# A change to a kernel

A Trainium2 kernel in raw Bass. Each change is traced through the code before it is run; then its result is given, and at the end why.

## The inputs

From the reference program:

~~~python
kernel_name = 'mk_conv_preact_d4_conv_nhwc32_r2_df3bb2'
~~~

The reference program's inputs, by name, type and shape:

~~~text
x: float32 [32, 32, 32, 32]
L0_conv_weight: float32 [1, 32, 32, 32, 32, 9]
L0_conv_bias_p: float32 [1, 32, 32, 32]
L0_conv_gamma: float32 [32]
L0_conv_beta: float32 [32]
L1_conv_weights: float32 [32, 32, 32, 32, 3, 3]
L2_conv_weight: float32 [1, 32, 32, 32, 32, 9]
L2_conv_bias_p: float32 [1, 32, 32, 32]
L2_conv_gamma: float32 [32]
L2_conv_beta: float32 [32]
L3_conv_weight: float32 [32, 32, 560, 32]
L3_conv_idx_a: int32 [496]
L3_conv_idx_b: int32 [496]
~~~

## The kernel

This version passes the check below. Parts that the changes do not touch are left out, as marked.

~~~python
from contextlib import ExitStack
import concourse.bass as bass
from concourse import mybir
F32 = mybir.dt.float32
F16 = mybir.dt.float16
BF16 = mybir.dt.bfloat16
I32 = mybir.dt.int32
ALU = mybir.AluOpType
ACT = mybir.ActivationFunctionType
X = mybir.AxisListType.X
P = 128
B = C = H = W = 32
G = 4
V = 32 // G
TAPS = 3
STATE = V * W * B
BLOCK = W * B
BLOCKS = 8
PIECES = 4
COLS = W // PIECES
CHUNKS = BLOCKS * PIECES
KINDS = 3
REACH = TAPS * C
CHUNK = KINDS * COLS * REACH
PIECE = COLS * B
ABS_DVE = 2048
SLOTS = 8
FIRST_SLOT = (0, 0, 4)
FRONT = 8
XSLOTS = 4
GN_COUNT = C * H * 2
BN_COUNT = B * H * W
GN_EPS = 1e-5
BN_EPS = 1e-5
HALF_SCALE = 1024.0
MASKS = 2
PAIRS = W * (W - 1) // 2
FEATS = 2 * W + PAIRS
PT = 4
TILED = PT * P
SQUARES = TILED - PAIRS
C4 = 4
NK = V * C // C4
POS = G * C4
FCOL = POS * B
PART = C * B
KPART = C // C4
GROUP = 4
NGROUP = NK // GROUP
WSLOTS = 4
WSTEP = PT * POS * W
HALF = GROUP // 2
GT = GROUP * PT
GCOLS = GROUP * C4 * B
OWN = HALF * C4 * W
ASLOTS = 2
BSLOTS = 4
FSLOTS = 8
LSLOTS = 3
TILES = NK * PT
def build(nc, x, w_conv, bias, gamma_beta, w_pairs, w_own, mats, sel_rows, sel_index, out):
    ctx = ExitStack()
    with ctx:
        def sb(name, shape, dt):
            return ctx.enter_context(nc.sbuf_tensor(name, shape, dt))
        def sem(name):
            return ctx.enter_context(nc.semaphore(name))
        def sems(name, n):
            return [sem(f"{name}{i}") for i in range(n)]
        state_a = sb("state_a", [P, STATE + BLOCK], F32)
        state_b = sb("state_b", [P, STATE + BLOCK], F32)
# ... lines 72 to 75 left out
        nothing = sb("nothing", [P, PIECE], F32)[:, :]
# ... lines 77 to 79 left out
        mats_sb = sb("mats_sb", [P, 5, P], F32)
        same_half, everywhere, same_channel, same_pair, identity = (mats_sb[:, n, :] for n in range(5))
        stats = sb("stats", [P, 6, 512], F32)
        red = stats[:, 0:2, :]
        mean, rstd, tmp_a, tmp_b = (stats[:, n, :] for n in range(2, 6))
        MB = BLOCKS * B
        sums = stats[:, 0:2, :].rearrange("p s n -> p (s n)")
        sums_sq = state_a[:, STATE:STATE + BLOCK]
        abs_sums = sb("abs_sums", [P, 2 * CHUNKS], F32)
        row_sums = sb("row_sums", [P, BLOCKS * W], F32)
        square_sums = sb("square_sums", [P, 2 * BLOCKS], F32)
        abs_sum = sb("abs_sum", [P, 1], F32)
        sc = sb("sc", [P, 32], F32)
# ... lines 93 to 98 left out
        sq_row = as_f32[:, 3 * CHUNK // 2:3 * CHUNK // 2 + BLOCK].rearrange("p (h n) -> p h n", h=2)
# ... lines 100 to 102 left out
        first = SLOTS // 2 * CHUNK
# ... lines 104 to 106 left out
        first = 4 * OWN + 2 * GCOLS
# ... lines 108 to 113 left out
        BESIDE = (FSLOTS + LSLOTS) * FCOL
        xn = state_b[:, BESIDE:BESIDE + 2 * PART].rearrange("p (s n) -> p s n", s=2)
        psum = ctx.enter_context(nc.psum_tensor("psum", [P, 8, 512], F32))
        x_in = sems("x_in", BLOCKS)
        consts_in = sem("consts_in")
        mats_in = sem("mats_in")
# ... lines 120 to 131 left out
        centred = sem("centred")
        xn_made = sem("xn_made")
        hi_made = sem("hi_made")
        front_made = sem("front_made")
        norm_made = sems("norm_made", 3)
        squares = sems("squares", 4)
        gn_red = sems("gn_red", 4)
        gn_acc = sems("gn_acc", 4)
        gn_sums = sems("gn_sums", 4)
        gn_ready = sems("gn_ready", 4)
        row_squared = sem("row_squared")
        row_summed = sem("row_summed")
        state_done = sems("state_done", 3)
# ... lines 145 to 152 left out
        masks_made = sems("masks_made", 2)
        masked = sems("masked", 2)
# ... lines 155 to 158 left out
        dve_chain = sem("dve_chain")
# ... lines 160 to 179 left out
        def blk(t, m):
            return t[:, m * BLOCK:(m + 1) * BLOCK]
        def rows_of(t, e):
            return t[:, e * 512:(e + 1) * 512]
        def normed(layer, m, j):
            aux = states[layer][1]
            first = (m + 1) * BLOCK + j * PIECE
            return aux[:, first:first + PIECE]
        def at(e):
            return (e % 2, e // 2) if e < FRONT else divmod(e, PIECES)
        def order(m, j):
            return 2 * j + m if m < 2 else PIECES * m + j
        def needed(n):
            m, j = divmod(n, PIECES)
            return order(min(m + 1, BLOCKS - 1), j)
        def slot(layer, n):
            return (n + FIRST_SLOT[layer]) % (PIECES if layer == 1 else SLOTS)
        def loads(layer, n):
            if layer == 0:
                return n // SLOTS + 1
            if layer == 1:
                return CHUNKS // SLOTS + n // PIECES + 1
            early = CHUNKS // SLOTS + (CHUNKS // PIECES if slot(2, n) < PIECES else 0)
            return early + n // SLOTS + 1
        def wait_normed(eng, layer, e):
            if layer == 1 and e < FRONT:
                eng.wait_ge(front_made, FRONT + e + 1)
            else:
                eng.wait_ge(norm_made[layer], e + 1 - (FRONT if layer == 1 else 0))
        def normalise(eng, layer, e):
            m, j = at(e)
            st = states[layer][0]
            old = st[:, m * BLOCK + j * PIECE:m * BLOCK + (j + 1) * PIECE]
            new = normed(layer, m, j) if layer == 1 else xn_ring[:, e % XSLOTS, :]
            if layer < 2:
                old, new = (t.rearrange("p (s b) -> p s b", b=B) for t in (old, new))
                m_op, r_op = (t[:, m * B:(m + 1) * B].unsqueeze(1).to_broadcast([P, COLS, B]) for t in (mean, rstd))
            else:
                old, new = (t.rearrange("p (q t b) -> p q t b", t=2, b=B) for t in (old, new))
                m_op, r_op = (t[:, j * PIECE // 2:(j + 1) * PIECE // 2].rearrange("p (q b) -> p q b", b=B)
                              .unsqueeze(2).to_broadcast([P, COLS // 2, 2, B]) for t in (mean, rstd))
            return (lambda: eng.tensor_tensor(new, old, m_op, ALU.subtract)), (lambda: eng.tensor_tensor(new, new, r_op, ALU.mult))
        def halves(layer, e):
            m, j = at(e)
            return normed(layer, m, j).bitcast(F16).rearrange("p (k n) -> p k n", k=2)
        @block.sync
        def _(sp):
            def load_weights(layer, n):
                s = slot(layer, n)
                sp.dma_start(wring[:, s, :], w_conv[layer][n]).then_inc(w_in[s], 16)
            def load_pairs(k):
                sp.dma_start(wpairs[:, k % WSLOTS, :], w_pairs[k]).then_inc(pairs_in[k % WSLOTS], 16)
            def load_own(grp, half):
                sp.dma_start(own_w[:, half, :, :], w_own[grp, half]).then_inc(own_in[half], 16)
            def signed(n):
                sp.wait_ge(signs_made, n + 1)
                sp.wait_ge(abs_made, n + 1)
            for m in range(BLOCKS):
                sp.dma_start(blk(state_a, m), blk(x, m)).then_inc(x_in[m], 16)
            sp.dma_start(mats_sb[:, :, :], mats).then_inc(mats_in, 16)
            for n in range(CHUNKS):
                if n >= SLOTS:
                    signed(n - SLOTS)
# ... lines 243 to 298 left out
        def _(pool):
            for dst, src in [(sel_i, sel_index), (row_id[:, :], sel_rows), (gb_sb[:, :], gamma_beta),
                             (bias_sb[0][:, :], bias[0]), (bias_sb[1][:, :], bias[1])]:
                pool.dma_start(dst, src).then_inc(consts_in, 16)
            pool.memset(nothing, 0.0).then_inc(nothing_set, 1)
            centre = [0]
            def xn_of(layer, e, made):
                if layer != 1:
                    pool.wait_ge(norm_made[layer], e - XSLOTS + 1)
                sub, mul = normalise(pool, layer, e)
                sub().then_inc(centred, 1)
                centre[0] += 1
                pool.wait_ge(centred, centre[0])
                mul().then_inc(made, 1)
            def low_half(layer, e):
                pool.wait_ge(hi_made, CHUNKS * (layer // 2) + e + 1)
                hv = halves(layer, e)
                pool.tensor_tensor(hv[:, 1, :], xn_ring[:, e % XSLOTS, :], hv[:, 0, :], ALU.subtract).then_inc(norm_made[layer], 1)
            def copy_near(layer, n):
                m, j = divmod(n, PIECES)
                wait_normed(pool, layer, order(m, j))
                if n >= PIECES:
                    pool.wait_ge(conv_done, CHUNKS * layer + n - PIECES + 1)
                dst, src = near[:, j, :], normed(layer, m, j)
                if layer != 1:
                    dst, src = dst.bitcast(F16), src.bitcast(F16)
                pool.tensor_copy(dst, src).then_inc(near_made, 1)
            for layer in range(3):
                pool.wait_ge(gn_ready[layer], 1)
                ready = 0
                for n in range(CHUNKS):
                    upto = min(CHUNKS, needed(n) + 3)
                    for e in range(ready, upto):
                        if e >= FRONT:
                            xn_of(layer, e, norm_made[1] if layer == 1 else xn_made)
                        if layer != 1 and e:
                            low_half(layer, e - 1)
                        if layer != 1 and e == CHUNKS - 1:
# ... lines 337 to 339 left out
            def copy_ring(k):
                if k % (2 * GROUP) == 0:
                    pool.wait_ge(parts_in[k // GROUP // 2], 16 * 4 * G)
                if k >= GROUP:
                    pool.wait_ge(gathered, (k - GROUP + 1) * PT)
                pool.tensor_copy(ring[:, k % GROUP, :].rearrange("p (g n) -> p g n", g=G),
                                 parts[:, k // KPART % 2, :, k % KPART * C4 * B:(k % KPART + 1) * C4 * B]).then_inc(ring_made, 1)
            def copy_own(grp):
                pool.wait_ge(part_made, grp // 2 + 1)
                if grp:
                    pool.wait_ge(own_used, 2 * grp)
                pool.tensor_copy(own_x, xn[:, grp // 2 % 2, grp % 2 * GCOLS:(grp % 2 + 1) * GCOLS]).then_inc(own_copied, 1)
            m_op, r_op = (t[:, 0:B].unsqueeze(1).to_broadcast([P, C, B]) for t in (mean, rstd))
            def normalise_part(i):
                if i >= 2:
                    pool.wait_ge(squared, 2 * (i - 1))
                    pool.wait_ge(hi_split, i - 1)
                    pool.wait_ge(lo_split, i - 1)
                    pool.wait_ge(own_copied, 2 * (i - 1))
                dst, src = (t.rearrange("p (c b) -> p c b", b=B) for t in (xn[:, i % 2, :], state_a[:, i * PART:(i + 1) * PART]))
                pool.tensor_tensor(dst, src, m_op, ALU.subtract).then_inc(part_centred, 1)
                pool.wait_ge(part_centred, i)
                pool.tensor_tensor(dst, dst, r_op, ALU.mult).then_inc(part_made, 1)
# ... lines 363 to 372 left out
        CONSTS = 16 * 5
        @block.scalar
        def _(act):
            def take_root(out, inv, nth):
                act.wait_ge(inverse, nth)
                act.activation(out, inv, ACT.Sqrt).then_inc(root, 1)
            def square(layer):
                st, aux = states[layer]
                for m in range(BLOCKS):
                    if layer == 0:
                        act.wait_ge(x_in[m], 16)
                    else:
                        act.wait_ge(state_done[0], m + 1)
                    act.activation(blk(aux, m), blk(st, m), ACT.Square).then_inc(squares[layer], 1)
            def sign_of(layer, n):
                done = CHUNKS * (layer // 2) + n
                act.wait_ge(w_in[slot(layer, n)], 16 * loads(layer, n))
                if done:
                    act.wait_ge(signs_made, done)
                act.activation(unused[:, :], wring[:, slot(layer, n), ABS_DVE:], ACT.Abs, accum_out=abs_sums[:, CHUNKS + n:CHUNKS + n + 1])
                act.activation(signs[:, n % PIECES, :], wring[:, slot(layer, n), :], ACT.Sign).then_inc(signs_made, 1)
            def high_half(layer, e):
                if e < FRONT:
                    act.wait_ge(front_made, FRONT * layer + e + 1)
                else:
                    act.wait_ge(xn_made, (CHUNKS - FRONT) * (layer // 2) + e - FRONT + 1)
                act.activation(halves(layer, e)[:, 0, :], xn_ring[:, e % XSLOTS, :], ACT.Copy).then_inc(hi_made, 1)
            def load_beyond(layer, n):
                m, j = divmod(n, PIECES)
                wait_normed(act, layer, needed(n))
                for quad, other in ((0, m + 1), (G - 1, m - 1)):
                    q = slice(quad * C, (quad + 1) * C)
                    src = normed(layer, other, j)[q, :] if 0 <= other < BLOCKS else nothing[q, :]
                    act.dma_start(beyond[q, j, :], src).then_inc(beyond_in[j], 16)
            def used(layer, n):
                if n >= PIECES:
                    act.wait_ge(conv_done, CHUNKS * layer + n - PIECES + 1)
            def square_half(layer, e):
                m = layer // 2
                if e or m:
                    act.wait_ge(rows_squared, 2 * BLOCKS * m + e)
                act.wait_ge(bank_free[e % 2], 1 + BLOCKS * layer + e // 2 + 1)
                act.activation(sq_out, rows_of(states[layer][1], e), ACT.Square,
                               accum_out=square_sums[:, e:e + 1]).then_inc(rows_squared, 1)
            def square_row(e):
                act.wait_ge(bank_free[e % 2], 1 + BLOCKS + e // 2 + 1)
                if e >= 2:
                    act.wait_ge(row_summed, e - 1)
                act.activation(sq_row[:, e % 2, :], rows_of(state_b, e), ACT.Square).then_inc(row_squared, 1)
            act.wait_ge(nothing_set, 1)
            for layer in range(3):
# ... lines 424 to 429 left out
                if layer == 2:
                    act.wait_ge(conv_done, CHUNKS * 2)
                    act.wait_ge(row_summed, 2 * BLOCKS)
                if layer != 1:
                    for n in range(2):
                        sign_of(layer, n)
                width = MB if layer < 2 else 512
                take_root(rstd[:, 0:width], tmp_a[:, 0:width], (1, 3, 4)[layer])
                if layer == 1:
                    for n in range(CHUNKS):
                        m, j = divmod(n, PIECES)
# ... lines 441 to 444 left out
                                       [:, 2 * j:2 * j + 2, PIECES * m:PIECES * (m + 1), :], ACT.Copy).then_inc(rest_made, 1)
                        if n > PIECES and j in (1, 2):
                            square_row(2 * (m - 1) + j - 1)
                    for e in range(2 * BLOCKS - 2, 2 * BLOCKS):
                        square_row(e)
                    continue
                m2 = layer // 2
                ready = 0
                for n in range(CHUNKS):
                    upto = min(CHUNKS, needed(n) + 3)
                    for e in range(ready, upto):
                        high_half(layer, e)
                    ready = max(ready, upto)
                    used(layer, n)
                    load_beyond(layer, n)
# ... lines 460 to 462 left out
                        square_half(layer, 2 * (n // PIECES - 1) + n % PIECES - 1)
                for e in range(2 * BLOCKS - 2, 2 * BLOCKS):
                    square_half(layer, e)
                take_root(sc[:, 11:12], sc[:, 15:16], (2, 0, 5)[layer])
                for m in range(BLOCKS):
                    act.wait_ge(bn_affine[m2], m + 1)
                    act.activation(blk(scratch, m), blk(scratch, m), ACT.Relu,
                                   accum_out=relu_sums[:, m:m + 1]).then_inc(relu_made[m2], 1)
                for m in range(MASKS, BLOCKS):
                    act.wait_ge(relu_made[m2], m + 1)
                    act.activation(blk(scratch, m), blk(scratch, m), ACT.Sign).then_inc(masks_made[m2], 1)
            for i in range(V):
                act.wait_ge(transposed, i + 1)
                act.activation(blk(state_b, i), blk(state_a, i), ACT.Square).then_inc(squares[3], 1)
            take_root(rstd[:, 0:B], tmp_a[:, 0:B], 6)
            def high(i):
                act.wait_ge(part_made, i + 1)
                if i >= 2:
                    act.wait_ge(parts_in[i - 2], 16 * 4 * G)
                act.activation(hi_lo[:, i % 2, 0, :], xn[:, i % 2, :], ACT.Copy, scale=HALF_SCALE).then_inc(hi_split, 1)
            def square_own(grp):
                act.wait_ge(part_made, grp // 2 + 1)
                if grp:
                    act.wait_ge(own_used, 2 * grp)
                act.activation(own_xsq, xn[:, grp // 2 % 2, grp % 2 * GCOLS:(grp % 2 + 1) * GCOLS],
                               ACT.Square).then_inc(squared, 1)
# ... lines 489 to 503 left out
        def _(dve):
            chain = [0]
            def link(ins):
                chain[0] += 1
                ins.then_inc(dve_chain, 1)
                dve.wait_ge(dve_chain, chain[0])
            def inverse_root(out, var, tmp, eps, nth):
                link(dve.tensor_scalar(var, var, eps, None, ALU.add))
                dve.reciprocal(tmp, var).then_inc(inverse, 1)
                dve.wait_ge(root, nth)
                link(dve.tensor_tensor(tmp, out, out, ALU.mult))
                link(dve.tensor_tensor(tmp, tmp, var, ALU.mult))
                link(dve.tensor_scalar(tmp, tmp, -0.5, 1.5, ALU.mult, ALU.add))
                link(dve.tensor_tensor(out, out, tmp, ALU.mult))
            dve.memset(sc[:, :], 0.0).then_inc(bank_free[0], 1)
            dve.memset(abs_sums[:, :], 0.0).then_inc(sums_cleared, 1)
            dve.memset(row_sums[:, 0:1], 0.0).then_inc(bank_free[1], 1)
            dve.memset(row_sums[:, 1:2], 0.0).then_inc(result_made, 2)
            dve.wait_ge(consts_in, CONSTS)
            dve.tensor_scalar(sel[:, :], sel_i, row_id[:, 0:1], None, ALU.is_equal).then_inc(sel_made, 1)
            def sum_rows(side, src, m, layer):
                dve.tensor_reduce(red[:, side, m * B:(m + 1) * B], blk(src, m).rearrange("p (h b) -> p b h", b=B), X,
                                  ALU.add).then_inc(gn_red[layer], 1)
            for layer in range(3):
                st, scratch = states[layer]
                if layer < 2:
                    for m in range(BLOCKS + 1):
                        if layer == 0 and m < BLOCKS:
                            dve.wait_ge(x_in[m], 16)
                            sum_rows(0, st, m, 0)
                        if m:
                            dve.wait_ge(squares[layer], m)
                            sum_rows(1, scratch, m - 1, layer)
                dve.wait_ge(gn_sums[layer], 1)
                width = MB if layer < 2 else 512
                total, total_sq = psum[:, 4, 0:width], psum[:, 5, 0:width]
                mn, rs, ta, tb = (t[:, 0:width] for t in (mean, rstd, tmp_a, tmp_b))
                link(dve.tensor_scalar(mn, total, 1.0 / GN_COUNT, None, ALU.mult))
                link(dve.tensor_tensor(ta, mn, mn, ALU.mult))
                link(dve.scalar_tensor_tensor(tb, total_sq, 1.0 / GN_COUNT, ta, ALU.mult, ALU.subtract))
                inverse_root(rs, tb, ta, GN_EPS, (1, 3, 4)[layer])
                dve.tensor_scalar(rs, rs, 1.0 if layer == 1 else HALF_SCALE, None, ALU.mult).then_inc(gn_ready[layer], 1)
                dve.wait_ge(gn_ready[layer], 1)
                for e in range(FRONT):
                    if layer != 1 and e >= XSLOTS:
                        dve.wait_ge(norm_made[layer], e - XSLOTS + 1)
                    sub, mul = normalise(dve, layer, e)
                    link(sub())
                    mul().then_inc(front_made, 1)
                if layer == 1:
                    link(dve.memset(sums, 0.0))
                    link(dve.memset(sums_sq, 0.0))
                    for e in range(2 * BLOCKS):
                        m, h = divmod(e, 2)
                        cols = slice(h * 512, (h + 1) * 512)
                        dve.wait_ge(conv_done, CHUNKS + PIECES * m + 3 + h)
                        dve.transpose(rows_of(scratch, e).rearrange("p (w b) -> p w b", b=B),
                                      psum[:, h, :].rearrange("p (w o) -> p w o", o=C)).then_inc(bank_free[h], 1)
                        dve.wait_ge(bank_free[h], 1 + BLOCKS + m + 1)
                        link(dve.tensor_tensor(sums[:, cols], sums[:, cols], rows_of(scratch, e), ALU.add))
                        dve.wait_ge(row_squared, e + 1)
                        dve.tensor_tensor(sums_sq[:, cols], sums_sq[:, cols], sq_row[:, h, :], ALU.add).then_inc(row_summed, 1)
                        dve.wait_ge(row_summed, e + 1)
                    continue
                m2 = layer // 2
# ... lines 569 to 572 left out
                def evacuate(e):
                    m, h = divmod(e, 2)
                    raw = rows_of(scratch, e).rearrange("p (w b) -> p w b", b=B)
                    dve.wait_ge(conv_done, CHUNKS * layer + PIECES * m + 3 + h)
                    dve.transpose(raw, psum[:, h, :].rearrange("p (w o) -> p w o", o=C)).then_inc(bank_free[h], 1)
                    dve.wait_ge(bank_free[h], 1 + BLOCKS * layer + m + 1)
                    dve.tensor_reduce(row_sums[:, e * 16:(e + 1) * 16], raw, X, ALU.add).then_inc(rows_summed, 1)
# ... lines 580 to 605 left out
                dve.scalar_tensor_tensor(sc[:, 3:4], sc[:, 24:25], sc[:, 0:1], sc[:, 23:24], ALU.mult,
                                         ALU.add).then_inc(bn_sums_in[m2], 1)
                dve.wait_ge(bn_sums[m2], 1)
                link(dve.tensor_scalar(sc[:, 6:8], psum[:, 4, 8:10], 1.0 / BN_COUNT, None, ALU.mult))
                link(dve.tensor_tensor(sc[:, 8:9], sc[:, 6:7], sc[:, 6:7], ALU.mult))
                link(dve.tensor_tensor(sc[:, 10:11], sc[:, 7:8], sc[:, 8:9], ALU.subtract))
                inverse_root(sc[:, 11:12], sc[:, 10:11], sc[:, 15:16], BN_EPS, 2 + 3 * m2)
                link(dve.tensor_tensor(sc[:, 4:5], sc[:, 11:12], gb_sb[:, 2 * m2:2 * m2 + 1], ALU.mult))
                link(dve.tensor_tensor(sc[:, 12:13], sc[:, 4:5], sc[:, 6:7], ALU.mult))
                link(dve.tensor_tensor(sc[:, 5:6], gb_sb[:, 2 * m2 + 1:2 * m2 + 2], sc[:, 12:13], ALU.subtract))
# ... lines 616 to 625 left out
                dve.wait_ge(relu_made[m2], BLOCKS)
                dve.tensor_reduce(sc[:, 13:14], relu_sums[:, :], X, ALU.add).then_inc(relu_red[m2], 1)
                dve.wait_ge(relu_total[m2], 1)
                link(dve.tensor_scalar(sc[:, 14:15], psum[:, 4, 24:25], 1.0 / (BN_COUNT * C), None, ALU.mult))
                for m in range(BLOCKS):
                    if m < MASKS:
                        dve.wait_ge(masked[m2], m + 1)
                    else:
                        dve.wait_ge(masks_made[m2], m - MASKS + 1)
                    dve.scalar_tensor_tensor(blk(st, m), blk(scratch, m), sc[:, 14:15], blk(st, m),
                                             ALU.mult, ALU.add).then_inc(state_done[layer], 1)
# ... lines 637 to 648 left out
            link(dve.tensor_scalar(mn, red[:, 0, 0:B], 1.0 / GN_COUNT, None, ALU.mult))
            link(dve.tensor_tensor(ta, mn, mn, ALU.mult))
            link(dve.scalar_tensor_tensor(tb, psum[:, 5, 0:B], 1.0 / GN_COUNT, ta, ALU.mult, ALU.subtract))
            inverse_root(rs, tb, ta, GN_EPS, 6)
            m_op, r_op = (t.unsqueeze(1).to_broadcast([P, C, B]) for t in (mn, rs))
            first, old = (t.rearrange("p (c b) -> p c b", b=B) for t in (xn[:, 0, :], state_a[:, 0:PART]))
            link(dve.tensor_tensor(first, old, m_op, ALU.subtract))
            dve.tensor_tensor(first, first, r_op, ALU.mult).then_inc(part_made, 1)
            def low(i):
                dve.wait_ge(part_made, i + 1)
                dve.wait_ge(hi_split, i + 1)
                dve.scalar_tensor_tensor(hi_lo[:, i % 2, 1, :], xn[:, i % 2, :], HALF_SCALE, hi_lo[:, i % 2, 0, :],
                                         ALU.mult, ALU.subtract).then_inc(lo_split, 1)
            def add_result(half):
                dve.wait_ge(mixed, (half + 1) * HALF * PT)
                cols = slice(half * HALF * C4 * B, (half + 1) * HALF * C4 * B)
                dve.tensor_tensor(state_a[:, cols], psum[:, 6 + half % 2, 0:HALF * C4 * B], state_a[:, cols], ALU.add
                                  ).then_inc(result_made, 1)
# ... lines 667 to 681 left out
        def _(pe):
            def conv(layer, it, j, started):
                binary = layer != 1
                pe.wait_ge(near_made, it * PIECES + (CHUNKS * layer + j + 1))
                pe.wait_ge(beyond_in[j], it * 32 + (32 * BLOCKS * layer + 32))
                if j < 2:
                    pe.wait_ge(bank_free[j], it + (BLOCKS * layer + 1))
                if binary:
                    pe.wait_ge(signs_made, it * PIECES + (CHUNKS * (layer // 2) + j + 1))
                    weights, here, there = signs, near.bitcast(F16), beyond.bitcast(F16)
                    here, there = (t.rearrange("p j (k s b) -> p j s k b", k=2, b=B) for t in (here, there))
                else:
                    pe.wait_ge(w_in[j], it * 16 + 16 * loads(1, j))
                    pe.wait_ge(rest_made, it * PIECES + (j + 1))
                    weights, here, there = wring, near, beyond
                    here, there = (t.rearrange("p j (s k b) -> p j s k b", k=1, b=B) for t in (here, there))
                pe.sem_inc(piece_begun, 1)
                weights = weights.rearrange("p n (l s r) -> p n l s r", l=KINDS, s=COLS)
                pairs = [(2, 0, 2, here), (0, 0, 2, here), (1, 2, 2, here), (2, 2, 2, here)]
                singles = [(0, 3, 1, there), (0, 2, 1, here), (1, 1, 1, here), (1, 0, 1, there)]
                for tiles in (pairs, singles):
                    for s in range(COLS):
                        col = j * COLS + s
                        lo, hi = max(col - 1, 0), min(col + 2, W)
                        spans = [(a, b) for a, b in ((lo, min(hi, W // 2)), (max(lo, W // 2), hi)) if a < b]
                        for k in range(2 if binary else 1):
                            for a, b in spans:
                                bank = a // (W // 2)
                                for g, (kind, quad, count, acts) in enumerate(tiles):
                                    q = slice(quad * C, (quad + count) * C)
                                    last = pe.matmul(psum[g * B:(g + 1) * B, bank, (a * C) % 512:(a * C) % 512 + (b - a) * C],
                                                     acts[q, j, s, k, :],
                                                     weights[q, j, kind, s, (a - col + 1) * C:(b - col + 1) * C],
                                                     start=(bank, g) not in started, stop=False, skip_group_check=True)
                                    started.add((bank, g))
                if not binary:
                    views = rest.rearrange("p j (q h b) -> p j q h b", q=2, b=B)
                    for q in range(2):
                        for g in range(G):
                            col = (2 * j + q) * P
                            last = pe.matmul(psum[g * B:(g + 1) * B, col // 512, col % 512:col % 512 + P], views[:, j, q, g, :],
                                             identity, start=False, stop=False, skip_group_check=True)
                last.then_inc(conv_done, 1)
            pe.wait_ge(mats_in, 16)
            for layer in range(3):
                if layer == 0:
                    pe.wait_ge(gn_red[0], 2 * BLOCKS)
                    pe.matmul(psum[:, 4, 0:MB], same_half, red[:, 0, 0:MB], start=True, stop=True)
                if layer == 1:
                    by_h = state_a[:, 0:STATE].rearrange("p (m h b) -> p h m b", m=BLOCKS, b=B)
                    for part in range(2):
                        ms = slice(part * BLOCKS // 2, (part + 1) * BLOCKS // 2)
                        pe.wait_ge(state_done[0], ms.stop)
                        for h in range(H):
                            pe.matmul(psum[:, 4, ms.start * B:ms.stop * B], same_half, by_h[:, h, ms, :],
                                      start=(part == 0 and h == 0), stop=(h == H - 1), skip_group_check=True)
                    pe.wait_ge(gn_red[1], BLOCKS)
                if layer < 2:
                    last = pe.matmul(psum[:, 5, 0:MB], same_half, red[:, 1, 0:MB], start=True, stop=True)
                else:
                    pe.wait_ge(row_summed, 2 * BLOCKS)
                    for side, total in enumerate((sums, sums_sq)):
                        by_t = total.rearrange("p (q t b) -> p q t b", t=2, b=B)
                        for t in range(2):
                            last = pe.matmul(psum[:, 4 + side, :], everywhere, by_t[:, :, t, :], start=(t == 0), stop=(t == 1))
                last.then_inc(gn_sums[layer], 1)
                with pe.Fori(0, BLOCKS) as it:
                    started = set()
                    for j in range(PIECES):
                        conv(layer, it, j, started)
                if layer == 1:
                    continue
                m = layer // 2
# ... lines 755 to 769 left out
            def gather(j, t):
                if t % PT == 0:
                    pe.wait_ge(ring_made, j * GROUP + (t // PT + 1))
                for side in range(2):
                    half = slice(side * 2 * W, (side + 1) * 2 * W)
                    bank = (0, ASLOTS)[side] + t % (ASLOTS, BSLOTS)[side]
                    last = pe.matmul(psum[:, bank, :], sel[half, t % PT * P:(t % PT + 1) * P],
                                     ring[half, t // PT, :], start=True, stop=True)
                last.then_inc(gathered, 1)
            def own_terms(half):
                for k in range(2):
                    for c in range(HALF * C4):
                        n = half * HALF * C4 + c
                        for g in range(G):
                            q = slice(g * W, (g + 1) * W)
                            last = pe.matmul(psum[q, 6 + half, c * B:(c + 1) * B], own_w[q, half, k, c * W:(c + 1) * W],
                                             (own_x, own_xsq)[k][q, n * B:(n + 1) * B],
                                             start=(k == 0 and c == 0), stop=False, skip_group_check=True)
                last.then_inc(own_used, 1)
# ... lines 789 to 841 left out
def _rearranged(np, inputs):
# ... lines 843 to 850 left out
    gb = np.stack([np.tile(inputs[n], G) for n in
# ... lines 852 to 859 left out
    mats = np.stack([p[:, None] // (2 * C) == p // (2 * C), np.ones((P, P), bool), p[:, None] % C == p % C,
                     p[:, None] % C // 2 == p % C // 2, p[:, None] == p], axis=1).astype(np.float32)
    own = np.arange(SQUARES, dtype=np.int32)
    sides = [np.concatenate([inputs[n].astype(np.int32), own]) for n in ("L3_conv_idx_a", "L3_conv_idx_b")]
    index = np.repeat(np.stack(sides), 2 * W, axis=0)
# ... lines 865 to 867 left out
def kernel(**inputs):
# ... lines 869 to 874 left out
    a = {k: nc.dram_tensor(f"in_{k}", v.shape, mybir.dt.from_np(v.dtype), kind="ExternalInput").ap()
         for k, v in arrays.items()}
    out = nc.dram_tensor("out_0", (P, STATE), F32, kind="ExternalOutput").ap()
# ... lines 878 to 883 left out
~~~

## The check

Each version is built for the chip and then run in the instruction-level simulator with its race detector on. The run must end, and the outputs must be finite and agree with the reference within bounds. A version can fail by a data race, a semaphore race, a deadlock, NaN or inf, wrong values, a read of memory that it has not written, or a refusal by the build. The simulator fills memory that was never written with NaN and refuses most reads of bytes that still belong to an earlier tile. The race detector takes semaphore waits and drains, with what follows from them, as order. Queue order serves between TensorE's matmuls and transposes, except in the row-tile case below; on another engine it does not order a compute instruction's write after an earlier compute instruction's read, whatever the distance. It also counts as data races, when nothing orders them, two engines on one PSUM bank and 32-partition quadrant, reads included; two matmuls from different row tiles of one tiling mode into one bank and quadrant; and two Pool instructions in which different Q7 cores both read or both write the same 16 partitions, the cores being counted from each operand's start partition. A wait on an engine's compute instruction covers its earlier compute instructions. Most reads of SBUF or PSUM bytes last written under another tensor's name are refused, padding included.

## Change 1, to the kernel above

~~~diff
--- before.py
+++ after.py
@@ -23,10 +23,11 @@
 REACH = TAPS * C
 CHUNK = KINDS * COLS * REACH
 PIECE = COLS * B
-ABS_DVE = 2048
+ABS_DVE = 1792
 SLOTS = 8
 FIRST_SLOT = (0, 0, 4)
 FRONT = 8
+STAT_GROUPS = (((0, 2), (2, 8)), ((0, 2), (2, 4), (4, 8)), ((0, 8),))
 XSLOTS = 4
 GN_COUNT = C * H * 2
 BN_COUNT = B * H * W
@@ -83,6 +84,7 @@
         red = stats[:, 0:2, :]
         mean, rstd, tmp_a, tmp_b = (stats[:, n, :] for n in range(2, 6))
         MB = BLOCKS * B
+        red_t = [stats[:, n, MB:2 * MB] for n in (2, 3)]
         sums = stats[:, 0:2, :].rearrange("p s n -> p (s n)")
         sums_sq = state_a[:, STATE:STATE + BLOCK]
         abs_sums = sb("abs_sums", [P, 2 * CHUNKS], F32)
@@ -132,7 +134,6 @@
         centred = sem("centred")
         xn_made = sem("xn_made")
         hi_made = sem("hi_made")
-        front_made = sem("front_made")
         norm_made = sems("norm_made", 3)
         squares = sems("squares", 4)
         gn_red = sems("gn_red", 4)
@@ -202,10 +203,9 @@
             early = CHUNKS // SLOTS + (CHUNKS // PIECES if slot(2, n) < PIECES else 0)
             return early + n // SLOTS + 1
         def wait_normed(eng, layer, e):
-            if layer == 1 and e < FRONT:
-                eng.wait_ge(front_made, FRONT + e + 1)
-            else:
-                eng.wait_ge(norm_made[layer], e + 1 - (FRONT if layer == 1 else 0))
+            eng.wait_ge(norm_made[layer], e + 1)
+        def group_of(layer, m):
+            return [first <= m < end for first, end in STAT_GROUPS[layer]].index(True)
         def normalise(eng, layer, e):
             m, j = at(e)
             st = states[layer][0]
@@ -236,7 +236,8 @@
                 sp.wait_ge(abs_made, n + 1)
             for m in range(BLOCKS):
                 sp.dma_start(blk(state_a, m), blk(x, m)).then_inc(x_in[m], 16)
-            sp.dma_start(mats_sb[:, :, :], mats).then_inc(mats_in, 16)
+                if m == 1:
+                    sp.dma_start(mats_sb[:, :, :], mats).then_inc(mats_in, 16)
             for n in range(CHUNKS):
                 if n >= SLOTS:
                     signed(n - SLOTS)
@@ -303,7 +304,8 @@
             pool.memset(nothing, 0.0).then_inc(nothing_set, 1)
             centre = [0]
             def xn_of(layer, e, made):
-                if layer != 1:
+                pool.wait_ge(gn_ready[layer], group_of(layer, at(e)[0]) + 1)
+                if layer != 1 and e >= XSLOTS:
                     pool.wait_ge(norm_made[layer], e - XSLOTS + 1)
                 sub, mul = normalise(pool, layer, e)
                 sub().then_inc(centred, 1)
@@ -324,13 +326,11 @@
                     dst, src = dst.bitcast(F16), src.bitcast(F16)
                 pool.tensor_copy(dst, src).then_inc(near_made, 1)
             for layer in range(3):
-                pool.wait_ge(gn_ready[layer], 1)
                 ready = 0
                 for n in range(CHUNKS):
                     upto = min(CHUNKS, needed(n) + 3)
                     for e in range(ready, upto):
-                        if e >= FRONT:
-                            xn_of(layer, e, norm_made[1] if layer == 1 else xn_made)
+                        xn_of(layer, e, norm_made[1] if layer == 1 else xn_made)
                         if layer != 1 and e:
                             low_half(layer, e - 1)
                         if layer != 1 and e == CHUNKS - 1:
@@ -376,14 +376,22 @@
             def take_root(out, inv, nth):
                 act.wait_ge(inverse, nth)
                 act.activation(out, inv, ACT.Sqrt).then_inc(root, 1)
+            def gn_root(layer, group):
+                first, end = STAT_GROUPS[layer][group]
+                cols = slice(first * B, end * B) if layer < 2 else slice(0, 512)
+                take_root(rstd[:, cols], tmp_a[:, cols], ((1, 2), (4, 5, 6), (7,))[layer][group])
             def square(layer):
                 st, aux = states[layer]
                 for m in range(BLOCKS):
                     if layer == 0:
                         act.wait_ge(x_in[m], 16)
                     else:
-                        act.wait_ge(state_done[0], m + 1)
-                    act.activation(blk(aux, m), blk(st, m), ACT.Square).then_inc(squares[layer], 1)
+                        act.wait_ge(state_done[0], min(m + 2, BLOCKS))
+                    act.activation(blk(aux, m + 1), blk(st, m), ACT.Square).then_inc(squares[layer], 1)
+                    if (layer, m) in ((0, BLOCKS - 1), (1, 1)):
+                        gn_root(layer, 0)
+                    if (layer, m) == (1, BLOCKS - 1):
+                        gn_root(1, 1)
             def sign_of(layer, n):
                 done = CHUNKS * (layer // 2) + n
                 act.wait_ge(w_in[slot(layer, n)], 16 * loads(layer, n))
@@ -392,10 +400,7 @@
                 act.activation(unused[:, :], wring[:, slot(layer, n), ABS_DVE:], ACT.Abs, accum_out=abs_sums[:, CHUNKS + n:CHUNKS + n + 1])
                 act.activation(signs[:, n % PIECES, :], wring[:, slot(layer, n), :], ACT.Sign).then_inc(signs_made, 1)
             def high_half(layer, e):
-                if e < FRONT:
-                    act.wait_ge(front_made, FRONT * layer + e + 1)
-                else:
-                    act.wait_ge(xn_made, (CHUNKS - FRONT) * (layer // 2) + e - FRONT + 1)
+                act.wait_ge(xn_made, CHUNKS * (layer // 2) + e + 1)
                 act.activation(halves(layer, e)[:, 0, :], xn_ring[:, e % XSLOTS, :], ACT.Copy).then_inc(hi_made, 1)
             def load_beyond(layer, n):
                 m, j = divmod(n, PIECES)
@@ -433,8 +438,8 @@
                 if layer != 1:
                     for n in range(2):
                         sign_of(layer, n)
-                width = MB if layer < 2 else 512
-                take_root(rstd[:, 0:width], tmp_a[:, 0:width], (1, 3, 4)[layer])
+                if layer == 2:
+                    gn_root(2, 0)
                 if layer == 1:
                     for n in range(CHUNKS):
                         m, j = divmod(n, PIECES)
@@ -445,6 +450,8 @@
                                        [:, 2 * j:2 * j + 2, PIECES * m:PIECES * (m + 1), :], ACT.Copy).then_inc(rest_made, 1)
                         if n > PIECES and j in (1, 2):
                             square_row(2 * (m - 1) + j - 1)
+                        if n == 10:
+                            gn_root(1, 2)
                     for e in range(2 * BLOCKS - 2, 2 * BLOCKS):
                         square_row(e)
                     continue
@@ -453,6 +460,8 @@
                 for n in range(CHUNKS):
                     upto = min(CHUNKS, needed(n) + 3)
                     for e in range(ready, upto):
+                        if layer == 0 and e == FRONT:
+                            gn_root(0, 1)
                         high_half(layer, e)
                     ready = max(ready, upto)
                     used(layer, n)
@@ -463,7 +472,7 @@
                         square_half(layer, 2 * (n // PIECES - 1) + n % PIECES - 1)
                 for e in range(2 * BLOCKS - 2, 2 * BLOCKS):
                     square_half(layer, e)
-                take_root(sc[:, 11:12], sc[:, 15:16], (2, 0, 5)[layer])
+                take_root(sc[:, 11:12], sc[:, 15:16], (3, 0, 8)[layer])
                 for m in range(BLOCKS):
                     act.wait_ge(bn_affine[m2], m + 1)
                     act.activation(blk(scratch, m), blk(scratch, m), ACT.Relu,
@@ -474,7 +483,7 @@
             for i in range(V):
                 act.wait_ge(transposed, i + 1)
                 act.activation(blk(state_b, i), blk(state_a, i), ACT.Square).then_inc(squares[3], 1)
-            take_root(rstd[:, 0:B], tmp_a[:, 0:B], 6)
+            take_root(rstd[:, 0:B], tmp_a[:, 0:B], 9)
             def high(i):
                 act.wait_ge(part_made, i + 1)
                 if i >= 2:
@@ -507,14 +516,14 @@
                 chain[0] += 1
                 ins.then_inc(dve_chain, 1)
                 dve.wait_ge(dve_chain, chain[0])
-            def inverse_root(out, var, tmp, eps, nth):
+            def inverse_root(out, var, tmp, eps, nth, scale=1.0):
                 link(dve.tensor_scalar(var, var, eps, None, ALU.add))
                 dve.reciprocal(tmp, var).then_inc(inverse, 1)
                 dve.wait_ge(root, nth)
                 link(dve.tensor_tensor(tmp, out, out, ALU.mult))
                 link(dve.tensor_tensor(tmp, tmp, var, ALU.mult))
-                link(dve.tensor_scalar(tmp, tmp, -0.5, 1.5, ALU.mult, ALU.add))
-                link(dve.tensor_tensor(out, out, tmp, ALU.mult))
+                link(dve.tensor_scalar(tmp, tmp, -0.5 * scale, 1.5 * scale, ALU.mult, ALU.add))
+                return dve.tensor_tensor(out, out, tmp, ALU.mult)
             dve.memset(sc[:, :], 0.0).then_inc(bank_free[0], 1)
             dve.memset(abs_sums[:, :], 0.0).then_inc(sums_cleared, 1)
             dve.memset(row_sums[:, 0:1], 0.0).then_inc(bank_free[1], 1)
@@ -522,47 +531,73 @@
             dve.wait_ge(consts_in, CONSTS)
             dve.tensor_scalar(sel[:, :], sel_i, row_id[:, 0:1], None, ALU.is_equal).then_inc(sel_made, 1)
             def sum_rows(side, src, m, layer):
-                dve.tensor_reduce(red[:, side, m * B:(m + 1) * B], blk(src, m).rearrange("p (h b) -> p b h", b=B), X,
+                dve.tensor_reduce(red_t[side][:, m * B:(m + 1) * B], src.rearrange("p (h b) -> p b h", b=B), X,
                                   ALU.add).then_inc(gn_red[layer], 1)
             for layer in range(3):
                 st, scratch = states[layer]
-                if layer < 2:
-                    for m in range(BLOCKS + 1):
-                        if layer == 0 and m < BLOCKS:
+                def add_state(ms):
+                    for m in ms:
+                        if m < MASKS:
+                            dve.wait_ge(masked[0], m + 1)
+                        else:
+                            dve.wait_ge(masks_made[0], m - MASKS + 1)
+                        dve.scalar_tensor_tensor(blk(state_a, m), blk(state_b, m), sc[:, 14:15], blk(state_a, m),
+                                                 ALU.mult, ALU.add).then_inc(state_done[0], 1)
+                def sum_group(layer, ms):
+                    for m in ms:
+                        if layer == 0:
                             dve.wait_ge(x_in[m], 16)
-                            sum_rows(0, st, m, 0)
-                        if m:
-                            dve.wait_ge(squares[layer], m)
-                            sum_rows(1, scratch, m - 1, layer)
-                dve.wait_ge(gn_sums[layer], 1)
-                width = MB if layer < 2 else 512
-                total, total_sq = psum[:, 4, 0:width], psum[:, 5, 0:width]
-                mn, rs, ta, tb = (t[:, 0:width] for t in (mean, rstd, tmp_a, tmp_b))
-                link(dve.tensor_scalar(mn, total, 1.0 / GN_COUNT, None, ALU.mult))
-                link(dve.tensor_tensor(ta, mn, mn, ALU.mult))
-                link(dve.scalar_tensor_tensor(tb, total_sq, 1.0 / GN_COUNT, ta, ALU.mult, ALU.subtract))
-                inverse_root(rs, tb, ta, GN_EPS, (1, 3, 4)[layer])
-                dve.tensor_scalar(rs, rs, 1.0 if layer == 1 else HALF_SCALE, None, ALU.mult).then_inc(gn_ready[layer], 1)
-                dve.wait_ge(gn_ready[layer], 1)
-                for e in range(FRONT):
-                    if layer != 1 and e >= XSLOTS:
-                        dve.wait_ge(norm_made[layer], e - XSLOTS + 1)
-                    sub, mul = normalise(dve, layer, e)
-                    link(sub())
-                    mul().then_inc(front_made, 1)
+                        else:
+                            dve.wait_ge(state_done[0], m + 1)
+                        if layer or m < 2:
+                            sum_rows(0, blk(state_a, m), m, layer)
+                        dve.wait_ge(squares[layer], m + 1)
+                        sum_rows(1, blk(state_b, m + 1), m, layer)
+                def finish_group(layer, group):
+                    first, end = STAT_GROUPS[layer][group]
+                    dve.wait_ge(gn_sums[layer], group + 1)
+                    cols = slice(first * B, end * B) if layer < 2 else slice(0, 512)
+                    total, total_sq = psum[:, 4, cols], psum[:, 5, cols]
+                    mn, rs, ta, tb = (t[:, cols] for t in (mean, rstd, tmp_a, tmp_b))
+                    link(dve.tensor_scalar(mn, total, 1.0 / GN_COUNT, None, ALU.mult))
+                    link(dve.tensor_tensor(ta, mn, mn, ALU.mult))
+                    link(dve.scalar_tensor_tensor(tb, total_sq, 1.0 / GN_COUNT, ta, ALU.mult, ALU.subtract))
+                    inverse_root(rs, tb, ta, GN_EPS, ((1, 2), (4, 5, 6), (7,))[layer][group],
+                                 1.0 if layer == 1 else HALF_SCALE).then_inc(gn_ready[layer], 1)
+                if layer == 0:
+                    sum_group(0, range(0, 2))
+                    finish_group(0, 0)
+                    sum_group(0, range(2, BLOCKS))
+                    finish_group(0, 1)
+                elif layer == 1:
+                    add_state(range(0, 3))
+                    sum_group(1, range(0, 2))
+                    finish_group(1, 0)
+                    add_state(range(3, BLOCKS))
+                    sum_group(1, range(2, 4))
+                    finish_group(1, 1)
+                else:
+                    finish_group(2, 0)
                 if layer == 1:
-                    link(dve.memset(sums, 0.0))
-                    link(dve.memset(sums_sq, 0.0))
                     for e in range(2 * BLOCKS):
                         m, h = divmod(e, 2)
+                        if e == 0:
+                            sum_group(1, range(4, BLOCKS))
+                        if e == 4:
+                            finish_group(1, 2)
                         cols = slice(h * 512, (h + 1) * 512)
                         dve.wait_ge(conv_done, CHUNKS + PIECES * m + 3 + h)
                         dve.transpose(rows_of(scratch, e).rearrange("p (w b) -> p w b", b=B),
                                       psum[:, h, :].rearrange("p (w o) -> p w o", o=C)).then_inc(bank_free[h], 1)
                         dve.wait_ge(bank_free[h], 1 + BLOCKS + m + 1)
-                        link(dve.tensor_tensor(sums[:, cols], sums[:, cols], rows_of(scratch, e), ALU.add))
-                        dve.wait_ge(row_squared, e + 1)
-                        dve.tensor_tensor(sums_sq[:, cols], sums_sq[:, cols], sq_row[:, h, :], ALU.add).then_inc(row_summed, 1)
+                        if m == 0:
+                            link(dve.tensor_copy(sums[:, cols], rows_of(scratch, e)))
+                            dve.wait_ge(row_squared, e + 1)
+                            dve.tensor_copy(sums_sq[:, cols], sq_row[:, h, :]).then_inc(row_summed, 1)
+                        else:
+                            link(dve.tensor_tensor(sums[:, cols], sums[:, cols], rows_of(scratch, e), ALU.add))
+                            dve.wait_ge(row_squared, e + 1)
+                            dve.tensor_tensor(sums_sq[:, cols], sums_sq[:, cols], sq_row[:, h, :], ALU.add).then_inc(row_summed, 1)
                         dve.wait_ge(row_summed, e + 1)
                     continue
                 m2 = layer // 2
@@ -609,7 +644,7 @@
                 link(dve.tensor_scalar(sc[:, 6:8], psum[:, 4, 8:10], 1.0 / BN_COUNT, None, ALU.mult))
                 link(dve.tensor_tensor(sc[:, 8:9], sc[:, 6:7], sc[:, 6:7], ALU.mult))
                 link(dve.tensor_tensor(sc[:, 10:11], sc[:, 7:8], sc[:, 8:9], ALU.subtract))
-                inverse_root(sc[:, 11:12], sc[:, 10:11], sc[:, 15:16], BN_EPS, 2 + 3 * m2)
+                link(inverse_root(sc[:, 11:12], sc[:, 10:11], sc[:, 15:16], BN_EPS, 3 + 5 * m2))
                 link(dve.tensor_tensor(sc[:, 4:5], sc[:, 11:12], gb_sb[:, 2 * m2:2 * m2 + 1], ALU.mult))
                 link(dve.tensor_tensor(sc[:, 12:13], sc[:, 4:5], sc[:, 6:7], ALU.mult))
                 link(dve.tensor_tensor(sc[:, 5:6], gb_sb[:, 2 * m2 + 1:2 * m2 + 2], sc[:, 12:13], ALU.subtract))
@@ -628,6 +663,8 @@
                 dve.wait_ge(relu_total[m2], 1)
                 link(dve.tensor_scalar(sc[:, 14:15], psum[:, 4, 24:25], 1.0 / (BN_COUNT * C), None, ALU.mult))
                 for m in range(BLOCKS):
+                    if layer == 0:
+                        break
                     if m < MASKS:
                         dve.wait_ge(masked[m2], m + 1)
                     else:
@@ -649,7 +686,7 @@
             link(dve.tensor_scalar(mn, red[:, 0, 0:B], 1.0 / GN_COUNT, None, ALU.mult))
             link(dve.tensor_tensor(ta, mn, mn, ALU.mult))
             link(dve.scalar_tensor_tensor(tb, psum[:, 5, 0:B], 1.0 / GN_COUNT, ta, ALU.mult, ALU.subtract))
-            inverse_root(rs, tb, ta, GN_EPS, 6)
+            link(inverse_root(rs, tb, ta, GN_EPS, 9))
             m_op, r_op = (t.unsqueeze(1).to_broadcast([P, C, B]) for t in (mn, rs))
             first, old = (t.rearrange("p (c b) -> p c b", b=B) for t in (xn[:, 0, :], state_a[:, 0:PART]))
             link(dve.tensor_tensor(first, old, m_op, ALU.subtract))
@@ -722,33 +759,43 @@
                             last = pe.matmul(psum[g * B:(g + 1) * B, col // 512, col % 512:col % 512 + P], views[:, j, q, g, :],
                                              identity, start=False, stop=False, skip_group_check=True)
                 last.then_inc(conv_done, 1)
+            def sum_over(layer, group):
+                first, end = STAT_GROUPS[layer][group]
+                cols = slice(first * B, end * B)
+                by_h = state_a[:, 0:STATE].rearrange("p (m h b) -> p h m b", m=BLOCKS, b=B)
+                if layer == 0 and group:
+                    for m in range(first, end):
+                        pe.wait_ge(x_in[m], 16)
+                    for h in range(H):
+                        pe.matmul(psum[:, 4, cols], same_half, by_h[:, h, first:end, :], start=(h == 0), stop=(h == H - 1))
+                pe.wait_ge(gn_red[layer], BLOCKS + 2 if layer == 0 and group else 2 * end)
+                if layer or not group:
+                    pe.matmul(psum[:, 4, cols], same_half, red_t[0][:, cols], start=True, stop=True)
+                pe.matmul(psum[:, 5, cols], same_half, red_t[1][:, cols], start=True, stop=True).then_inc(gn_sums[layer], 1)
             pe.wait_ge(mats_in, 16)
             for layer in range(3):
-                if layer == 0:
-                    pe.wait_ge(gn_red[0], 2 * BLOCKS)
-                    pe.matmul(psum[:, 4, 0:MB], same_half, red[:, 0, 0:MB], start=True, stop=True)
-                if layer == 1:
-                    by_h = state_a[:, 0:STATE].rearrange("p (m h b) -> p h m b", m=BLOCKS, b=B)
-                    for part in range(2):
-                        ms = slice(part * BLOCKS // 2, (part + 1) * BLOCKS // 2)
-                        pe.wait_ge(state_done[0], ms.stop)
-                        for h in range(H):
-                            pe.matmul(psum[:, 4, ms.start * B:ms.stop * B], same_half, by_h[:, h, ms, :],
-                                      start=(part == 0 and h == 0), stop=(h == H - 1), skip_group_check=True)
-                    pe.wait_ge(gn_red[1], BLOCKS)
                 if layer < 2:
-                    last = pe.matmul(psum[:, 5, 0:MB], same_half, red[:, 1, 0:MB], start=True, stop=True)
+                    for group, (first, end) in enumerate(STAT_GROUPS[layer]):
+                        if layer == 1 and group == 2:
+                            break
+                        sum_over(layer, group)
                 else:
                     pe.wait_ge(row_summed, 2 * BLOCKS)
                     for side, total in enumerate((sums, sums_sq)):
                         by_t = total.rearrange("p (q t b) -> p q t b", t=2, b=B)
                         for t in range(2):
                             last = pe.matmul(psum[:, 4 + side, :], everywhere, by_t[:, :, t, :], start=(t == 0), stop=(t == 1))
-                last.then_inc(gn_sums[layer], 1)
-                with pe.Fori(0, BLOCKS) as it:
-                    started = set()
-                    for j in range(PIECES):
-                        conv(layer, it, j, started)
+                    last.then_inc(gn_sums[layer], 1)
+                done = 2 if layer == 1 else 0
+                for first, end in ((0, done), (done, BLOCKS)):
+                    if first == end:
+                        continue
+                    with pe.Fori(first, end) as it:
+                        started = set()
+                        for j in range(PIECES):
+                            conv(layer, it, j, started)
+                    if layer == 1 and end == done:
+                        sum_over(1, 2)
                 if layer == 1:
                     continue
                 m = layer // 2
~~~

### Trace

1. Hunks in order.
- Constants: `ABS_DVE` becomes 1792, and `STAT_GROUPS` splits the statistics by block m.
- `red_t` names columns 256..511 of `stats` rows 2 and 3.
- `front_made` is removed. `wait_normed` uses `norm_made` alone, and `group_of` is new.
- SP loads `mats` after x block 1.
- Pool makes every normalised piece and waits `gn_ready[layer]` per group.
- ACT gains `gn_root` and writes squares to aux block m+1. Root counts are renumbered 1..9.
- DVE: `inverse_root` takes a scale and returns its last instruction. `add_state`, `sum_group` and `finish_group` are new. The front normalising goes, and the memsets of `sums` and `sums_sq` become first-trip copies.
- PE: `sum_over` writes banks 4 and 5. The layer 1 loop splits at m=2.

2. Root numbering. In DVE program order the reciprocals are layer 0 groups (1, 2), batch norm (3), layer 1 groups (4, 5, 6), layer 2 (7), batch norm (8) and the last stage (9). ACT uses the same numbers: `((1, 2), (4, 5, 6), (7,))`, `(3, 0, 8)` and 9. `3 + 5 * m2` gives 3 and 8. These agree.

3. `gn_red` in layer 0. For m=0 and 1, both sides are summed, giving 4. For m=2..7 only side 1 is summed, giving 6 more, 10 in all. PE waits 4 for group 0 and `BLOCKS + 2` = 10 for group 1. In layer 1 each m gives 2, and the waits are 4, 8 and 16. No count is unreachable or short.

4. `red_t` space. Columns 256..511 of `mean` and `rstd` are outside the statistics columns 0..255 used in layers 0 and 1. Side 0 columns for m≥2 in layer 0 are unwritten, but `if layer or not group` keeps PE from reading them. Layer 2 overwrites them only after `gn_sums[2]`, which follows PE's reads in queue order.

5. Do squares collide with normalised pieces? In layer 0, `blk(aux, m + 1)` holds the square of m, and `normed(0, m, j)` writes that same block. Group 0 writes blocks 1 and 2 after `gn_ready[0]` = 1, which follows DVE's reductions of both. Squares of m=2..7 sit in blocks 3..8. Pool e=8 is m=2 and waits `gn_ready[0]` = 2. Disjoint or ordered.

6. Layer 1 squares overwrite `state_b` block m+1, which `add_state(m + 1)` reads. ACT waits `min(m + 2, BLOCKS)`: m=0 waits 2, m=1 waits 3 and m=7 waits 8. `add_state(range(0, 3))` supplies 3 before DVE waits for squares 1 and 2, so there is neither an overwrite nor a cycle.

7. Bank 4 in layer 0. PE runs group 0: after `gn_red[0]` reaches 4 it writes `psum[:, 4, 0:64]`, then `psum[:, 5, 0:64]`, incrementing `gn_sums[0]` to 1. DVE then enters `finish_group(0, 0)`: `dve.wait_ge(gn_sums[layer], group + 1)` passes at 1, and `tensor_scalar(mn, total, ...)` reads `psum[:, 4, 0:64]`.

8. What does PE do next? `sum_over(0, 1)` has `layer == 0 and group`, so it runs `for m in range(first, end): pe.wait_ge(x_in[m], 16)` for m=2..7. It then issues 32 matmuls into `psum[:, 4, 64:256]`. The wait on `gn_red[layer]` for 10 stands after those matmuls. Does any earlier wait cover DVE's bank 4 read?
- `x_in[2..7]` is incremented by SP's loads of x, which SP issues with no wait on DVE.
- `gn_red[0]` ≥ 4, already met, comes from reductions ahead of the DVE read.
- `mats_in` is also a DMA.
Nothing carries DVE's read of `total` to PE. In the reverse direction, `gn_sums[0]` = 1 covers only group 0's matmuls, so DVE does not wait for the 32 either.

9. Is this a conflict although columns differ (0..63 against 64..255)? The Trainium skill's PSUM page says a collision goes by bank and 32-partition quadrant, even at disjoint columns. It says the hardware does not arbitrate. Bank 4 holds 512 fp32, and both accesses span all 128 partitions, hence all four quadrants. The stated check also counts two engines on one bank and quadrant, so this is a data race.

10. Is the same present for bank 5? The group 1 bank 5 matmul follows the `gn_red[0]` ≥ 10 wait. Those increments come from DVE reductions queued after `finish_group(0, 0)`, whose `link` calls waited on each PSUM read. Bank 5 is ordered. In layer 1, group 1 bank 4 is written after `gn_red[1]` ≥ 8, also following the group 0 reads. Only layer 0's early matmuls escape.

11. Could an earlier deadlock hide it? For group 0, DVE needs squares 1 and 2, PE needs `gn_red[0]` = 4, and ACT finishes all eight squares before `gn_root(0, 0)`. All are supplied by the x loads, the constant and `mats` loads and Pool's memset of `nothing`, none of which waits for these engines. The 32 matmuls need only x and `mats`, so both sides are reached.

12. Later layer 0 progress. ACT takes root 2 at e=8, met at n=3 (upto 10). Before it, `load_beyond(0, 2)` wants `norm_made[0]` ≥ 6, and Pool gives low half 5 after making e=6. Pool's e=8 waits `gn_ready[0]` = 2, which ACT's root then frees. No cycle is visible.

13. Layer 1 progress. At n=10, upto is 17, so Pool stops at e=16 (m=4) for `gn_ready[1]` = 3. Convolutions of m=0 and 1 need only pieces up to m=2. ACT at n=10 needs `norm_made[1]` ≥ 15, within group 1. `square_row(3)` precedes root 6 and DVE's e=3 precedes `finish_group(1, 2)`. PE reaches `sum_over(1, 2)` after m=1, with `gn_red[1]` = 16 from DVE's e=0. It moves on.

14. First-trip copies. At m=0 both halves of `sums` and `sums_sq` are written by `tensor_copy` before m=1 adds to them, so no unwritten bytes are read. The `ABS_DVE` lines on the DVE side are left out.

15. Weighing. Counts, aliases and progress hold on the printed lines. The bank 4 pair in layer 0 is unordered in both directions on every schedule: DVE's `total` read in `finish_group(0, 0)` against PE's `by_h` matmuls in `sum_over(0, 1)`. It is also met early, before any output. The forecast is a data race, as a PSUM bank conflict.

Verdict before the run: it fails with a data race (chance of passing: 4 in 100).

### Result

The version failed with a data race.

~~~text
PsumBankConflict: PSUM bank conflict (core 0): DVE READ(psum) and the earlier PE WRITE(psum) both use PSUM bank 4, partitions 0-31, and nothing orders them: the earlier instruction is PE instruction #11 and engine DVE is only synchronized with PE instructions through #2.
Prior Instruction I-5328 :  PE Matmult out=[dt.float32@psum_set+2112:[[4096, 128], [1, 192]]] in=[dt.float32@state_a_set+2304:[[9216, 128], [1024, 6], [1, 32]], dt.float32@mats_sb_set:[[640, 128], [1, 128]]] start_tensor_calc=False stop_tensor_calc=False tile_size=(128, 128) tile_position=(0, 0) 
Current Instruction I-3695 : DVE TensorScalarPtr wait:S[gn_sums0]>=1 out=[dt.float32@stats_set+1024:[[3072, 128], [1, 64]]] in=[dt.float32@psum_set+2048:[[4096, 128], [1, 64]], 0.00048828125] op0=AluOpType.mult reverse0=False op1=AluOpType.bypass reverse1=False apply_transpose=False is_tensor_scalar_addr=False is_scalar_tensor_tensor=False is_tensor_tensor_scan=False negate_second_output=False  update:S[dve_chain]++1
~~~

## Trying a fix

Step 8 found this fault: PE instruction #11 writes `[1, 192]` columns in bank 4, and DVE's read waits only `gn_sums0` >= 1, covering PE through #2. PE needs `gn_ready[0]` >= 1 before those matmuls; the later `gn_red` wait would idle them until all reductions.

~~~diff
--- before.py
+++ after.py
@@ -765,4 +765,5 @@
                 by_h = state_a[:, 0:STATE].rearrange("p (m h b) -> p h m b", m=BLOCKS, b=B)
                 if layer == 0 and group:
+                    pe.wait_ge(gn_ready[0], 1)
                     for m in range(first, end):
                         pe.wait_ge(x_in[m], 16)
~~~

The increment of `gn_ready[0]` sits on the last DVE instruction of `finish_group(0, 0)`, after the linked reads of banks 4 and 5, so the matmuls follow them. ACT supplies root 1 after its squares, which need x and Pool's memset of `nothing`, so no cycle forms. DVE's second bank 4 read waits `gn_sums[0]` = 2. The remaining risk is a fault this early stop hid, in layer 1's split or in left-out lines. Chance of passing: 80 in 100.

The patched version passed the check.

The run confirms that the added wait removes the conflict in the simulator; the patched version was not run on a chip. It cures the fault, with more order than needed: `gn_ready[0]` also waits for `gn_root(0, 0)`, which ACT issues after all eight squares. The 32 matmuls can start only after that work. By the printed lines a wait on `inverse` for 1 would also order the pair, since the first reciprocal follows the linked reads of `total` and `total_sq`; that variant was not run.

## Why change 1 failed

The rule is the stated check's and the PSUM page's: two engines on one bank and 32-partition quadrant conflict even at disjoint columns, unless something orders them. Before the change, layer 0 wrote bank 4 once for its group-norm sums, and DVE's read waited `gn_sums[0]` behind that.

A chip would be exposed too: the page measured matmul writes against VectorE reads raising `PSUM_COLLISION`, with wrong data. No run here shows whether these two overlap there.

The trace in hindsight. The forecast was right, and by the real cause. Steps 7 to 9 decided it.

Recounted: `gn_red[0]` reaches 4, then 10; `gn_red[1]` waits are 4, 8 and 16; roots run 1 to 9; upto is 10 at n=3 and 17 at n=10.

The result settles the race. Since the repair adds one PE wait in layer 0, the patched version's pass also supports steps 2 to 6 and 12 to 14 in the simulator. The new wait also orders layer 0's group 1 bank 5 matmul after DVE's group 0 read, so the pass does not test that part of step 10, which rests on the printed lines. Step 14 left the DVE side of `ABS_DVE` open because its lines are left out.

To carry over. When work is split into groups that reuse a PSUM bank and 32-partition quadrant, check that each later group's first matmul, not only its last, is ordered after the other engine's read of the earlier group, or that the read is ordered after all of the later group's matmuls; disjoint columns do not separate them.
